# A change to a kernel

A Trainium2 kernel in Tile. Each change is traced through the code before it is run; then its result is given, and at the end why.

## The inputs

The reference program's inputs, by name, type and shape:

~~~text
L0_attn_x: float32 [16, 256, 256]
L0_attn_wq: float32 [256, 256]
L0_attn_wk: float32 [64, 256]
L0_attn_wv: float32 [64, 256]
L0_attn_wo: float32 [256, 256]
L0_ffn_Wr: float32 [8, 256]
L0_ffn_Wg: float32 [8, 256, 128]
L0_ffn_Wu: float32 [8, 256, 128]
L0_ffn_Wd: float32 [8, 128, 256]
L0_ffn_Wg_s: float32 [256, 128]
L0_ffn_Wu_s: float32 [256, 128]
L0_ffn_Wd_s: float32 [128, 256]
L1_attn_qkv_w: float32 [3072, 256]
L1_attn_g_w: float32 [2048, 256]
L1_attn_b_w: float32 [16, 256]
L1_attn_gk_w: float32 [16, 256]
L1_attn_conv_w: float32 [3072, 4]
L1_attn_out_norm_w: float32 [128]
L1_attn_o_w: float32 [256, 2048]
L1_ffn_lut: float32 [16]
L1_ffn_gate_idx: int32 [688, 256]
L1_ffn_up_idx: int32 [688, 256]
L1_ffn_down_idx: int32 [256, 688]
~~~

## The kernel

This version passes the check below. Parts that the changes do not touch are left out, as marked.

~~~python
from contextlib import ExitStack
from itertools import cycle
import numpy as np
import concourse.bass as bass
import concourse.tile as tile
from concourse import mybir
from concourse._compat import with_exitstack
F32 = mybir.dt.float32
I32 = mybir.dt.int32
U8 = mybir.dt.uint8
F16 = mybir.dt.float16
BF16 = mybir.dt.bfloat16
F32R = mybir.dt.float32r
AF = mybir.ActivationFunctionType
ALU = mybir.AluOpType
AX = mybir.AxisListType
PSUM = bass.MemoryType.PSUM
DRAM = bass.MemoryType.DRAM
P = 128
B, S, D = 16, 256, 256
NT = B * S // P
NSB = NT // 4
EPS = 1e-5
# ... lines 24 to 27 left out
G = H1 // KV1
LEVELS = (2, 4, 8, 16, 32)
XS = 2.0**12
WS, NS, OS, HS = 2.0**13, 2.0**10, 20.0, 0.5
PS0_BUFS = {"s": 3, "m": 3, "e": 1, "y": 1}
PS0_ROLE = {"s": "s", "t": "s", "p": "m", "n": "e", "v": "m", "o": "m", "r": "s", "e": "e", "y": "y", "l": "m", "g": "m"}
PS_BUFS = {"pr": 2, "fr": 3, "bk": 3}
INTER1, NLUT = 688, 16
LOOKED_UP = (("gidx", INTER1, D), ("uidx", INTER1, D), ("didx", D, INTER1))
FC = [(i * P, min(P, INTER1 - i * P)) for i in range((INTER1 + P - 1) // P)]
def bcast(ap, axis, n):
    shape = list(ap.shape)
    shape.insert(axis, n)
    return ap.unsqueeze(axis).to_broadcast(shape)
def weave(*parts):
    turns = sorted((lo + (hi - lo) * (k + 0.5) / n, at, g) for at, (g, n, lo, hi) in enumerate((*x, 0, 1)[:4] if len(x) == 2 else x for x in parts) if g is not None for k in range(n))
    for _, _, g in turns:
        next(g, None)
@with_exitstack
def kernel_body(ctx: ExitStack, tc: tile.TileContext, a, out):
    nc = tc.nc
    PE, ACT, DVE, POOL = nc.tensor, nc.scalar, nc.vector, nc.gpsimd
    persist = ctx.enter_context(tc.tile_pool(name="persist", bufs=1))
    dram = ctx.enter_context(tc.tile_pool(name="scratch", bufs=1, space=DRAM))
    psum = None
    ident = persist.tile([P, P], F32, tag="ident", name="ident")
    nc.sync.dma_start(out=ident, in_=a["ident"])
    x = persist.tile([P, NT, D], F32, tag="x", name="x")
    def load_x(tiles):
        nc.sync.dma_start(
            out=x[:, tiles.start : tiles.stop, :],
            in_=a["x"][P * tiles.start : P * tiles.stop, :].rearrange("(n p) d -> p n d", p=P),
        )
    load_x(slice(0, 2))
    neghalf = persist.tile([P, 16], F32, tag="neghalf", name="neghalf")
    POOL.memset(neghalf, -0.5)
    def rsqrt_(t, n):
        POOL.tensor_tensor(t, t, neghalf[:, :n], ALU.pow)
    identh = persist.tile([P, P], F16, tag="identh", name="identh")
    DVE.tensor_copy(identh, ident)
    def normed(pool, name, tiles, xn, scale):
        n = len(tiles)
        st = pool.tile([P, 4, 6], F32, tag="ln_st", name=f"st_{name}", bufs=2)
        mv = pool.tile([P, 4, 2], F32, tag="ln_mv", name=f"mv_{name}", bufs=2)
        rs = pool.tile([P, 4], F32, tag="ln_rs", name=f"rs_{name}", bufs=2)[:, :n]
        for i, t in enumerate(tiles):
            DVE.bn_stats(st[:, i, :], x[:, t, :])
            DVE.bn_aggr(mv[:, i, :], st[:, i, :])
        DVE.tensor_scalar(rs, mv[:, :n, 1], EPS, None, ALU.add)
        rsqrt_(rs, n)
        if scale != 1:
            DVE.tensor_scalar(rs, rs, scale, None, ALU.mult)
        for i, t in enumerate(tiles):
            DVE.tensor_scalar(xn[i], x[:, t, :], mv[:, i, 0:1], rs[:, i : i + 1], ALU.subtract, ALU.mult)
    def halve(pair, src):
        ACT.copy(pair[0], src)
        DVE.tensor_tensor(pair[1], src, pair[0].bitcast(F32) if pair[0].dtype == F32R else pair[0], ALU.subtract)
    def three(ps, l, r):
        todo = [(c, m, n) for c in range(2) for m, n in ((0, 0), (0, 1), (1, 0))]
        for k, (c, m, n) in enumerate(todo):
            PE.matmul(ps, lhsT=l[m][:, c], rhs=r[n][:, c], start=k == 0, stop=k == len(todo) - 1)
    def normed_pair(pool, tiles, tag, bufs, bank, dt=F32R, scale=1):
        n, nm = len(tiles), f"{tag}_{tiles[0]}"
        xn = pool.tile([P, n, D], F32, tag="ln_xn", name=f"xn_{nm}", bufs=1)
        normed(pool, nm, tiles, [xn[:, i] for i in range(n)], scale)
        pair = [pool.tile([P, 2, n * P], dt, tag=f"{tag}{m}", name=f"{tag}{m}_{nm}", bufs=bufs) for m in range(2)]
        cs = 4 // n
        for c0 in range(0, 2, cs):
            pt = bank(f"xnp_{nm}_{c0}").rearrange("p (c t) -> p c t", c=cs)
            for c in range(cs):
                for i in range(n):
                    PE.transpose(pt[:, c, i * P : (i + 1) * P], xn[:, i, (c0 + c) * P : (c0 + c + 1) * P], ident)
            halve([t[:, c0 : c0 + cs] for t in pair], pt)
        return pair
    ones = persist.tile([P, P], F32, tag="ones", name="ones")
    POOL.memset(ones, 1.0)
    def greatest_of(p, bank, ts, name, sizes=()):
        n = len(ts)
        m = p.tile([P, n], F32, tag="mx", name=f"mx_{name}", bufs=2)
        for k, parts in enumerate(ts):
            mk = p.tile([P, len(parts)], F32, tag=f"mk{k}", name=f"mk_{name}_{k}", bufs=2)
            for l, t in enumerate(parts):
                t = t("max")
                DVE.tensor_reduce(mk[:, l : l + 1], t, AX.XY if len(t.shape) == 3 else AX.X, ALU.max, apply_absolute_value=True)
                yield
            DVE.tensor_reduce(m[:, k : k + 1], mk, AX.X, ALU.max)
        for k, size in sizes:
            DVE.tensor_tensor(m[:, k : k + 1], m[:, k : k + 1], size, ALU.mult)
        pm = bank(f"pm_{name}")
        PE.transpose(pm[:n, :P], m, ident)
        mt = p.tile([n, 1], F32, tag="mt", name=f"mt_{name}", bufs=2)
        DVE.tensor_reduce(mt, pm[:n, :P], AX.X, ALU.max)
        diag = p.tile([n, n], F32, tag="diag", name=f"diag_{name}", bufs=2)
        DVE.tensor_scalar(diag, ident[:n, :n], mt[:, 0:1], None, ALU.mult)
        pb = bank(f"pb_{name}")
        PE.matmul(pb[:, :n], lhsT=ones[:n, :], rhs=diag, start=True, stop=True)
        out = p.tile([P, n], F32, tag="most", name=f"most_{name}", bufs=2)
        DVE.tensor_scalar(out, pb[:, :n], 1e-12, None, ALU.max)
        return out
    def scales(p, most, name, bufs=2):
        n = most.shape[-1]
        up, down = (p.tile([P, n], F32, tag=f"{k}_{name[:2]}", name=f"{k}_{name}", bufs=bufs) for k in ("up", "down"))
        DVE.reciprocal(up, most)
        DVE.tensor_scalar(up, up, WS, None, ALU.mult)
        DVE.tensor_scalar(down, most, 1.0 / (WS * NS), None, ALU.mult)
        return up, down
    def split(pair, t, scale):
        ACT.activation(pair[0], t, AF.Copy, scale=scale)
        DVE.scalar_tensor_tensor(pair[1], t, scale, pair[0], ALU.mult, ALU.subtract)
    def now(g):
        while True:
            try:
                next(g)
            except StopIteration as e:
                return e.value
    wl = {k: dram.tile([cols, rows], F32, tag=f"wl_{k}", name=f"wl_{k}") for k, rows, cols in LOOKED_UP}
    def lookups(pool, bank):
        R, L = P // NLUT, 688
        def small(n, shape, dt=F32):
            return pool.tile([P] + shape, dt, tag=f"lk_{n}", name=f"lk_{n}", bufs=1)
        lut, value, entry, rest = small("lut", [1]), small("value", [1]), small("entry", [R]), small("rest", [R])
        nc.sync.dma_start(out=lut, in_=bcast(a["lut"], 1, R).unsqueeze(2))
        nc.sync.dma_start(out=value, in_=a["value"])
        nc.sync.dma_start(out=entry, in_=a["rows8"])
        parts = small("parts", [R, 3], BF16)
        DVE.tensor_scalar(entry, entry, lut[:, 0:1], None, ALU.mult)
        DVE.tensor_copy(parts[:, :, 0], entry)
        DVE.tensor_tensor(rest, entry, parts[:, :, 0], ALU.subtract)
        DVE.tensor_copy(parts[:, :, 1], rest)
        DVE.tensor_tensor(parts[:, :, 2], rest, parts[:, :, 1], ALU.subtract)
        yield
        flat = {}
        for name in wl:
            flat[name] = dram.tile([P, 2 * L], BF16, tag=f"ix_{name}", name=f"ix_{name}")
            src = a[name].rearrange("(p m) -> p m", p=P)
            for at in range(0, 2 * L, L):
                ix = pool.tile([P, L], I32, tag="lk_w", name=f"ix_{name}_{at}", bufs=1)
                xb = pool.tile([P, L], BF16, tag="lk_o", name=f"xb_{name}_{at}")
                nc.sync.dma_start(out=ix, in_=src[:, at : at + L])
                POOL.tensor_copy(xb, ix)
                nc.sync.dma_start(out=flat[name][:, at : at + L], in_=xb)
                yield
        for name, rows, cols in LOOKED_UP:
            n = rows // R
            for c in range(0, cols, P):
                m = min(P, cols - c)
                src = flat[name].rearrange("p m -> (p m)")[c * rows : (c + m) * rows].rearrange("(r m) -> r m", r=R)
                w = pool.tile([P, L], F32, tag="lk_w", name=f"lk_w_{name}_{c}", bufs=1)[:m, :rows].rearrange("p (r n) -> p r n", r=R)
                step = L // m
                for k0 in range(0, n, step):
                    ks = min(step, n - k0)
                    xb = pool.tile([P, L], BF16, tag="lk_x", name=f"xr_{name}_{c}_{k0}")[:, : ks * m]
                    nc.sync.dma_start(out=xb, in_=bcast(src[:, k0 * m : (k0 + ks) * m], 0, NLUT))
                    hot = pool.tile([P, L], BF16, tag="lk_o", name=f"hot_{name}_{c}_{k0}")[:, : ks * m]
                    DVE.tensor_scalar(hot, xb, value[:, 0:1], None, ALU.is_equal)
                    ps = bank(f"lk_{name}_{c}_{k0}")[:m, : ks * R * 3].rearrange("p (k r n) -> p r k n", k=ks, n=3)
                    for k in range(ks):
                        PE.matmul(ps[:, :, k, :], lhsT=hot[:, k * m : (k + 1) * m], rhs=parts, start=True, stop=True)
                    DVE.tensor_reduce(w[:, :, k0 : k0 + ks], ps, AX.X, ALU.add)
                    yield
                nc.sync.dma_start(out=wl[name][c : c + m, :], in_=w.rearrange("p r n -> p (r n)"))
    conv = persist.tile([P, 24, 4], F32, tag="conv", name="conv")
    onw, onw_size, most_conv = (persist.tile([P, 1], F32, tag=n, name=n) for n in ("onw", "onw_size", "most_conv"))
    beta = persist.tile([P, NT, H1], F32, tag="beta", name="beta")
    xd = [[dram.tile([P, 2, 512], F16, tag=f"xd{s}_{n}", name=f"xd{s}_{n}") for n in range(2)] for s in range(NSB)]
    al_d, dc_d = (dram.tile([NT, H1, P], F32, tag=n, name=n) for n in ("al_d", "dc_d"))
    ws = {}
    halves = lambda k, cols=slice(None): [a[k][c * P : (c + 1) * P, cols] for c in range(2)]
    def weights(j, p, one, stage):
        home = persist if j % 2 == 0 else p
        tile = lambda name, shape, dt=F32: home.tile([P] + shape, dt, tag=name, name=f"{name}_{j}", bufs=1)
        sources = lambda name, srcs: [lambda use, n=n, src=src: stage(f"{name}_{use}_{n}", src) for n, src in enumerate(srcs)]
        wqkv = [tile(f"wqkv{n}", [2, (G + 2) * P], F16) for n in range(2)]
        blocks = [(slice(G * j * P, G * (j + 1) * P), slice(0, G * P))]
        blocks += [(slice(at * P, (at + 1) * P), slice(to * P, (to + 1) * P)) for at, to in ((H1 + j, G), (H1 + KV1 + j, G + 1))]
        parts = sources(f"q{j}", [t for cols, _ in blocks for t in halves("qkvT", cols)])
        most = yield from greatest_of(p, one, [parts], f"q_{j}")
        up, down = scales(home, most, f"q_{j}", 1)
        for n, part in enumerate(parts):
            split([w[:, n % 2, blocks[n // 2][1]] for w in wqkv], part("split"), up[:, 0:1])
            yield
        cv = tile("cv", [G + 2, 4])
        for n, (at, to, m) in enumerate(((G * j, 0, G), (H1 + j, G, 1), (H1 + KV1 + j, G + 1, 1))):
            DVE.tensor_scalar(cv[:, to : to + m, :], conv[:, at : at + m, :], down[:, 0:1], None, ALU.mult)
        sv = tile("sv", [2])
        DVE.tensor_tensor(sv[:, 0:1], most[:, 0:1], most_conv, ALU.mult)
        DVE.tensor_scalar(sv[:, 0:1], sv[:, 0:1], 1e-12, 1e12, ALU.max, ALU.min)
        DVE.reciprocal(sv[:, 0:1], sv[:, 0:1])
        DVE.tensor_tensor(sv[:, 1:2], sv[:, 0:1], sv[:, 0:1], ALU.mult)
        DVE.tensor_scalar(sv[:, 1:2], sv[:, 1:2], DK * EPS, None, ALU.mult)
        ws[j] = dict(wqkv=wqkv, cv=cv, sv=sv)
        wg = [tile(f"wga{n}", [2, G * P], F16) for n in range(2)]
        wo = [tile(f"woa{n}", [G, D], F16) for n in range(2)]
        parts = sources(f"g{j}", halves("gT", slice(G * j * P, G * (j + 1) * P)) + [a["oT"][(G * j + h) * P : (G * j + h + 1) * P, :] for h in range(G)])
        most = yield from greatest_of(p, one, [parts[:2], parts[2:]], f"g_{j}", [(1, onw_size)])
        up, down = scales(home, most, f"g_{j}", 1)
        out = tile("outs", [3])
        DVE.tensor_tensor(out[:, 2:3], up[:, 1:2], onw, ALU.mult)
        for n, part in enumerate(parts):
            if n < 2:
                split([w[:, n] for w in wg], part("split"), up[:, 0:1])
            else:
                split([w[:, n - 2] for w in wo], part("split"), out[:, 2:3])
            yield
        DVE.tensor_scalar(out[:, 0:1], up[:, 0:1], OS / WS, None, ALU.mult)
        DVE.scalar_tensor_tensor(out[:, 1:2], down[:, 1:2], NS / OS, most[:, 0:1], ALU.mult, ALU.mult)
        ws[j].update(wg=wg, wo=wo, gdown=down, out=out)
    def gates(p, one):
        nc.sync.dma_start(out=conv, in_=a["conv"].rearrange("(n p) k -> p n k", p=P))
        nc.sync.dma_start(out=onw, in_=a["onw"].unsqueeze(1))
        DVE.scalar_tensor_tensor(onw_size, onw, -1.0, onw, ALU.mult, ALU.max)
        st = p.tile([P, 2, 2 * H1], F32, tag="ga", name="st_bgk", bufs=1)
        nc.sync.dma_start(out=st, in_=a["bgkT"].rearrange("(c p) n -> p c n", p=P))
        most = yield from greatest_of(p, one, [[lambda use: st], [lambda use: conv]], "bg")
        up, down = scales(p, most, "bg", 1)
        DVE.tensor_copy(most_conv, most[:, 1:2])
        bgk = [p.tile([P, 2, 2 * H1], F16, tag=f"bgk{n}", name=f"bgk{n}", bufs=1) for n in range(2)]
        split(bgk, st, up[:, 0:1])
        def of(b):
            xT = normed_pair(p, range(2 * b, 2 * b + 2), "xT3", 1, one, F16, NS)
            for d, t in zip(xd[b // 2], xT):
                nc.sync.dma_start(out=d[:, :, b % 2 * S : b % 2 * S + S], in_=t)
# ... lines 250 to 253 left out
            parts = p.tile([P, 4, 2, 2 * H1], F32, tag="ga", name=f"ga_{b}", bufs=1)
            z, e, l, g = (parts[:, n] for n in range(4))
            g, bt = g[:, :, :H1], beta[:, 2 * b : 2 * b + 2, :]
            DVE.tensor_scalar(z, pz, down[:, 0:1], None, ALU.mult)
            DVE.scalar_tensor_tensor(e, z, -1.0, z, ALU.mult, ALU.min)
            ACT.activation(e, e, AF.Exp)
            DVE.tensor_scalar(l, e, 1.0, None, ALU.add)
            DVE.tensor_scalar(bt, z[:, :, :H1], 0.0, None, ALU.is_ge)
            DVE.tensor_tensor(bt, bt, e[:, :, :H1], ALU.max)
            DVE.reciprocal(l[:, :, :H1], l[:, :, :H1])
            DVE.tensor_tensor(bt, bt, l[:, :, :H1], ALU.mult)
            ACT.activation(l[:, :, H1:], l[:, :, H1:], AF.Ln)
            DVE.scalar_tensor_tensor(g, z[:, :, H1:], 0.0, l[:, :, H1:], ALU.min, ALU.subtract)
            gd = p.tile([P, 2 * H1], F32, tag="gd", name=f"gd_{b}", bufs=1)
            ACT.activation(gd.rearrange("p (i h) -> p i h", i=2), g, AF.Exp, scale=1.0 / 16.0)
            yield
            pa = one(f"gc_{b}")
            PE.transpose(pa[: 2 * H1, :P], gd, ident)
            al, dc = p.tile([2 * H1, 2 * P], F32, tag="al", name=f"al_{b}", bufs=1).rearrange("p (n t) -> n p t", n=2)
# ... lines 273 to 279 left out
    def layer0(l0):
        wpool = l0.enter_context(tc.tile_pool(name="w0", bufs=1))
        p = l0.enter_context(tc.tile_pool(name="a", bufs=2))
        def bank(name, tag, dt=F32):
            return psum.tile([P, 512 if dt == F32 else 1024], dt, tag=PS0_ROLE[tag], name=name, bufs=PS0_BUFS[PS0_ROLE[tag]])
        def load(name, shape, src, queue=nc.scalar):
            t = wpool.tile(list(shape), F32, tag=name, name=f"w_{name}")
            queue.dma_start(out=t, in_=src)
            return t
        def load_pair(name, shape, srcs):
            pair = [wpool.tile([P] + list(shape), F32R, tag=f"{name}{m}", name=f"w_{name}{m}") for m in range(2)]
            for n, (at, src) in enumerate(srcs):
                hi, lo = (at(t) for t in pair)
                st = p.tile([P, 512], F32, tag="e32", name=f"st_{name}_{n}", bufs=3)
                st = st[:, : hi.shape[1] * hi.shape[2]].rearrange("p (c n) -> p c n", c=hi.shape[1])
                nc.sync.dma_start(out=st, in_=src)
                halve((hi, lo), st)
            return pair
        cpn = lambda src: src.rearrange("(c p) n -> p c n", p=P)
        whole = lambda t: t
# ... lines 300 to 302 left out
        for n in ("cmask", "cmaskT"):
            st = p.tile([P, P], F32, tag="t1", name=f"st_{n}", bufs=1)
            nc.sync.dma_start(out=st, in_=a[n])
            mb.append(wpool.tile([P, P], BF16, tag=n, name=f"w_{n}"))
            DVE.tensor_copy(mb[-1], st)
        identb = wpool.tile([P, P], BF16, tag="identb", name="identb")
        DVE.tensor_copy(identb, ident)
        Qt, Kt, V, qd, kd = [], [], [], [], []
        zero, one_ = (p.tile([P, S], BF16, tag=n, name=n, bufs=1) for n in ("zero", "one"))
        POOL.memset(zero, 0.0)
        POOL.memset(one_, 1.0)
        for n in range(3):
            Qt.append(wpool.tile([P, 4, 4, 2, P], BF16, tag=f"Qt{n}", name=f"Qt{n}"))
            Kt.append(wpool.tile([P, 2, 4, S], BF16, tag=f"Kt{n}", name=f"Kt{n}"))
# ... lines 317 to 321 left out
            qd.append(dram.tile([51, 2, 16 * S], BF16, tag=f"qd{n}", name=f"qd{n}"))
            kd.append(dram.tile([6, 8, 2, 2, 4 * S], BF16, tag=f"kd{n}", name=f"kd{n}"))
            nc.sync.dma_start(out=qd[n][48:].rearrange("n f (h t) -> (n f h) t", t=S), in_=zero[:96])
        for n in range(4):
            V.append(wpool.tile([P, 2, KV0, 25], BF16, tag=f"V{n}", name=f"V{n}"))
            POOL.memset(V[n][:, :, :, 0:1], 1.0)
        def prepare(b):
# ... lines 329 to 332 left out
            t1 = p.tile([P, 3, S], F32, tag="t1", name=f"t1_{b}", bufs=1)
            both = p.tile([P, 9 * S // 2], F32, tag="both", name=f"both_{b}", bufs=1)
            t2 = both[:, : 3 * S].rearrange("p (n t) -> p n t", n=3)
            def two(k, n0):
                ps = bank(f"{k}_{b}", "p").rearrange("p (n t) -> p n t", n=2)
                for n in range(2):
                    three(ps[:, n], [t[:, :, (n0 + n) * P : (n0 + n + 1) * P] for t in wqkv], xT)
                return ps
# ... lines 341 to 346 left out
            kv = p.tile([P, S], F32, tag="kv", name=f"kv_{b}", bufs=1)
# ... lines 348 to 372 left out
            vf = p.tile([P, 2, KV0, 8], F32, tag="vf", name=f"vf_{b}", bufs=1)
# ... lines 374 to 380 left out
        def greatest(b):
# ... lines 382 to 388 left out
            nm = p.tile([P, 2, 32], F32, tag="nm", name=f"nm_{b}")
# ... lines 390 to 405 left out
            np_ = p.tile([P, 2, 3, 32], BF16, tag="np", name=f"np_{b}", bufs=1)
            rest = p.tile([P, 2, 32], F32, tag="nr", name=f"nr_{b}", bufs=1)
# ... lines 408 to 414 left out
            nt = p.tile([96, S], BF16, tag="nt", name=f"nt_{b}", bufs=1)
            DVE.tensor_copy(nt, pt[:96, :S])
            nd = dram.tile([96, S], BF16, tag="nd", name=f"nd_{b}", bufs=2)
# ... lines 418 to 422 left out
        def attention(b):
            qt, kt, v = Qt[b % 3], Kt[b % 3], V[b % 4]
            on = p.tile([P, 2, D], F32, tag="on", name=f"on_{b}", bufs=1)
            def weights(g):
                g2, half = g // 2, g % 2
                eh, el = [], []
                for n, (k, i) in enumerate(((0, 0), (0, 1), (1, 1))):
# ... lines 430 to 433 left out
                    e32 = p.tile([P, 4, P], F32, tag="e32", name=f"e32_{b}_{g}_{n}", bufs=3)
                    ACT.activation(e32, ps, AF.Exp, scale=SC0)
                    for name, es in (("eh", eh), ("el", el)):
                        es.append(p.tile([P, 4, P], F16, tag=name, name=f"{name}_{b}_{g}_{n}", bufs=5))
# ... lines 438 to 441 left out
            def values(g, eh, el):
# ... lines 443 to 448 left out
                sums = p.tile([P, 2, 4, 8], F32, tag="sums", name=f"sums_{b}_{g}", bufs=1)
                rinv = p.tile([P, 2, 4], F32, tag="rinv", name=f"rinv_{b}_{g}", bufs=1)
# ... lines 451 to 462 left out
            oT = [p.tile([P, 2, S], F32R, tag=f"oT{m}", name=f"oT{m}_{b}", bufs=1) for m in range(2)]
# ... lines 464 to 475 left out
        def route(b, xT):
            pr = bank(f"pr_{b}", "r")
            three(pr[:NE, :S], wr, xT)
            lT = p.tile([P, S], F32, tag="h", name=f"lT_{b}")[:NE]
# ... lines 480 to 484 left out
            def small(n, w=NE):
                return p.tile([P, 2, w], F32, tag=f"rt_{n}", name=f"rt_{n}_{b}", bufs=1)
# ... lines 487 to 509 left out
            DVE.tensor_tensor(hot[1], hot[1], w2.to_broadcast([P, 2, NE]), ALU.mult)
            DVE.tensor_tensor(cs, cs, hot[1], ALU.add)
            pc = bank(f"pc_{b}", "r")
            for i in range(2):
                PE.transpose(pc[:NE, i * P : (i + 1) * P], cs[:, i, :], ident)
            cT = p.tile([P, S], F32, tag="h", name=f"cT_{b}")[:NE]
            ACT.copy(cT, pc[:NE, :S])
            cd = dram.tile([NE, S], F32, tag="cd", name=f"cd_{b}", bufs=2)
# ... lines 518 to 520 left out
        def ready(b):
            xT = normed_pair(p, range(2 * b, 2 * b + 2), "xT2", 2, lambda n: bank(n, "r"), F16, NS)
            yield
            routed[b] = xT, (yield from route(b, xT))
            yield
        def experts(b):
# ... lines 527 to 530 left out
            def up(e):
                if e < NE:
                    cb = p.tile([P, S], F32, tag="cb", name=f"cb_{b}_{e}", bufs=2)
                    nc.sync.dma_start(out=cb, in_=bcast(comb[e], 0, P))
                pgu = bank(f"pgu_{b}_{e}", "s" if last else "e").rearrange("p (n t) -> p n t", n=2)
                for n, w in enumerate((wg, wu)):
                    three(pgu[:, n], [t[:, e] for t in w], xT)
                h = p.tile([P, S], F32, tag="h", name=f"h_{b}_{e}")
                ACT.activation(h, pgu[:, 0], AF.Tanh, scale=half_down[:, 0:1])
                yield
                DVE.scalar_tensor_tensor(h, h, 1.0, pgu[:, 1], ALU.add, ALU.mult)
                DVE.scalar_tensor_tensor(h, pgu[:, 0], 0.5 * HS / (WS * NS) ** 2, h, ALU.mult, ALU.mult)
                if e < NE:
                    POOL.tensor_tensor(h, h, cb, ALU.mult)
                pair = [p.tile([P, S], F16, tag=f"h{m}", name=f"h{m}_{b}_{e}") for m in range(2)]
                halve(pair, h)
                yield
                return pair
            def down(e, pair):
                for i in range(2):
                    for k, (m, n) in enumerate(((0, 0), (0, 1), (1, 0))):
                        PE.matmul(
                            y[:, i], lhsT=pair[m][:, i * P : (i + 1) * P], rhs=wd[n][:, e, :],
                            start=e == order[0] and i == k == 0, stop=e == order[-1] and i == 1 and k == 2)
            h = yield from up(order[0])
            for n, e in enumerate(order):
                nxt = (yield from up(order[n + 1])) if n < NE else None
                down(e, h)
                h = nxt
                yield
            xs = x[:, 2 * b : 2 * b + 2, :]
            DVE.scalar_tensor_tensor(xs, y, y_down[:, 0:1], xs, ALU.mult, ALU.add)
            yield
        wo = load_pair("wo", [2, D], [(whole, cpn(a["woT"]))])
        iota8 = load("iota8", [P, NE], a["iota8"].unsqueeze(0).to_broadcast([P, NE]))
        def pieces(name, rearr):
            def bring(src):
                def stage(use):
                    t = p.tile([P, 512], F32, tag="e32", name=f"st_{name}_{use}_{src.offset}", bufs=3)
                    t = t[:, : src.shape[1] * src.shape[2]].rearrange("p (c n) -> p c n", c=src.shape[1])
                    nc.sync.dma_start(out=t, in_=src)
                    return t
                return stage
            return [bring(rearr(a[name][e : e + 2])) for e in range(0, NE, 2)] + [bring(rearr(a[f"{name}_s"].unsqueeze(0)))]
# ... lines 575 to 577 left out
        half_down, y_down = (wpool.tile([P, 1], F32, tag=n, name=n) for n in ("half_down", "y_down"))
        experts_down = []
        def pair_of(name, shape):
            return [wpool.tile([P] + shape, F16, tag=f"{name}{m}", name=f"w_{name}{m}") for m in range(2)]
        wg, wu, wd, wr = pair_of("wg", [NE + 1, 2, INTER0]), pair_of("wu", [NE + 1, 2, INTER0]), pair_of("wd", [NE + 1, D]), pair_of("wr", [2, NE])
        def expert_weights():
            most = yield from greatest_of(p, lambda n: bank(n, "r"), srcs + [[lambda use: wr32]], "experts")
            up_, down = scales(wpool, most, "experts", 1)
            experts_down.append(down)
            DVE.tensor_scalar(half_down, down[:, 0:1], 0.5, None, ALU.mult)
            DVE.tensor_tensor(y_down, most[:, 0:1], most[:, 1:2], ALU.mult)
            DVE.scalar_tensor_tensor(y_down, y_down, 1.0 / (HS * WS), most[:, 2:3], ALU.mult, ALU.mult)
            split(wr, wr32, up_[:, 3:4])
            for n in (NE // 2, *range(NE // 2)):
                for k, w in enumerate((wg, wu, wd)):
                    at = [t[:, 2 * n : min(2 * n + 2, NE + 1)] for t in w]
                    split(at if k == 2 else [t.rearrange("p e c n -> p (e c) n") for t in at], srcs[k][n]("split"), up_[:, k : k + 1])
                    yield
        of = []
        def ready_gates():
            of.append((yield from gates(p, lambda n: bank(n, "g"))))
        def to_gates(b):
            yield from of[0](b)
        def stage(name, src):
            t = p.tile([P, 512], F32, tag="e32", name=f"st_{name}", bufs=3)[:, : src.shape[-1]]
            nc.sync.dma_start(out=t, in_=src)
            return t
        STREAMS = ((prepare, 7, -3.4, -2.4), (greatest, 26, -1.7, -0.55), (attention, 34, 0, 0.9), (ready, 5, 1.3, 1.75), (experts, 28, 1.75, 2.65), (to_gates, 3, 2.65, 3.15))
        LOOK, LOAD, EXW, GTW = (120, 1, 16), (26, 5, 16), (31, -2.4, 1), (3, 1, 1.2)
        TAIL = {B - 2: ((1.2, 1.5), (1.5, 2.3), (2.3, 2.6)), B - 1: ((0.95, 1.1), (1.1, 1.9), (1.9, 2.2))}
        at = lambda b, k: TAIL[b][k - 3] if k > 2 and b in TAIL else STREAMS[k][2:]
        weave(*((make(b), n, *(b + t for t in at(b, k))) for b in range(B) for k, (make, n, *_) in enumerate(STREAMS)), (lookups(p, lambda n: bank(n, "l")), *LOOK), (weights(0, p, lambda n: bank(n, "g"), stage), *LOAD), (expert_weights(), *EXW), (ready_gates(), *GTW))
    def attention1(l1):
        gated_delta(tc, l1, a, x, ident, identh, ones, psum, (xd, al_d, dc_d, beta), ws, weights, rsqrt_)
    def ffn(l3):
        wpool = l3.enter_context(tc.tile_pool(name="w3", bufs=1))
        p = l3.enter_context(tc.tile_pool(name="c", bufs=2))
        NF, tags = len(FC), {"g": 2, "u": 2, "y": 2, "t": 2}
        def bank(name, tag):
            return psum.tile([P, 512], F32, tag=tag, name=name, bufs=tags[tag])
        def pairs(name, shape):
            return [wpool.tile([P] + shape, F32R, tag=f"{name}{m}", name=f"{name}{m}") for m in range(2)]
        wg1, wu1, wd1 = pairs("wg1", [2, NF * P]), pairs("wu1", [2, NF * P]), pairs("wd1", [NF, D])
        for pair, k in ((wg1, "gidx"), (wu1, "uidx")):
            for c in range(2):
                t = p.tile([P, NF * P], F32, tag="st", name=f"st_{k}_{c}")
                POOL.memset(t[:, INTER1:], 0.0)
                nc.sync.dma_start(out=t[:, :INTER1], in_=wl[k][c * P : (c + 1) * P, :])
                halve([w[:, c] for w in pair], t)
        t = p.tile([P, NF, D], F32, tag="std", name="std", bufs=1)
        POOL.memset(t[:, NF - 1, :], 0.0)
        for n, (r0, rows) in enumerate(FC):
            nc.sync.dma_start(out=t[:rows, n, :], in_=wl["didx"][r0 : r0 + rows, :])
        halve(wd1, t)
        def up(s, xT, h):
            for n in range(NF):
                pg, pu = bank(f"fg_{s}_{n}", "g"), bank(f"fu_{s}_{n}", "u")
                for ps, w in ((pg, wg1), (pu, wu1)):
                    three(ps, [t[:, :, n * P : (n + 1) * P] for t in w], xT)
                sg = p.tile([P, 512], F32, tag="sg1", name=f"sg1_{s}_{n}", bufs=3)
                ACT.activation(sg, pg, AF.Silu)
                DVE.tensor_tensor(sg, sg, pu, ALU.mult)
                ACT.copy(h[0][:, n, :], sg)
                POOL.tensor_tensor(h[1][:, n, :], sg, h[0][:, n, :].bitcast(F32), ALU.subtract)
                yield
        def down(s, h):
            y = p.tile([P, 4, D], F32, tag="y", name=f"y_{s}")
            for i2 in range(2):
                py = bank(f"fy_{s}_{i2}", "y").rearrange("p (i n) -> p i n", i=2)
                for i in range(2):
                    at = slice((2 * i2 + i) * P, (2 * i2 + i + 1) * P)
                    todo = [(n, m, o) for n in range(NF) for m, o in ((0, 0), (0, 1), (1, 0))]
                    for k, (n, m, o) in enumerate(todo):
                        PE.matmul(py[:, i, :], lhsT=h[m][:, n, at], rhs=wd1[o][:, n, :], start=k == 0, stop=k == len(todo) - 1)
                    if i == 0:
                        yield
                DVE.tensor_tensor(y[:, 2 * i2 : 2 * i2 + 2], x[:, 4 * s + 2 * i2 : 4 * s + 2 * i2 + 2, :], py, ALU.add)
                yield
            nc.sync.dma_start(out=out[512 * s : 512 * (s + 1), :].rearrange("(n p) d -> p n d", p=P), in_=y)
        ahead = lambda s: normed_pair(p, range(4 * s, 4 * s + 4), "xT4", 2, lambda n: bank(n, "t"))
        xT, last = ahead(0), None
        for s in range(NSB):
            now = xT
            h = [p.tile([P, NF, 512], F32R, tag=f"h{m}", name=f"h{m}_{s}") for m in range(2)]
            weave((up(s, now, h), NF), (last, 5))
            xT = ahead(s + 1) if s + 1 < NSB else None
            last = down(s, h)
        for _ in last:
            pass
    for phase in (layer0, attention1, ffn):
        with ExitStack() as stack:
            psum = stack.enter_context(tc.tile_pool(name=f"ps_{phase.__name__}", bufs=1, space=PSUM))
            phase(stack)
def gated_delta(tc, ctx, a, x, ident, identh, ones, psum, made, ws, weights, rsqrt_):
    nc = tc.nc
    PE, ACT, DVE, POOL = nc.tensor, nc.scalar, nc.vector, nc.gpsimd
    xd, al_d, dc_d, beta = made
    wp = ctx.enter_context(tc.tile_pool(name="w2", bufs=1))
    p = ctx.enter_context(tc.tile_pool(name="b", bufs=2))
    def bank(name, tag, dt=F32):
        return psum.tile([P, 512 if dt == F32 else 1024], dt, tag=tag, name=name, bufs=PS_BUFS[tag])
    one = lambda name: bank(name, "pr")
    def const(name, shape=(P, P), dt=F32):
        t = wp.tile(list(shape), dt, tag=name, name=f"c_{name}")
        nc.sync.dma_start(out=t, in_=a[name])
        return t
    nf = p.tile([P, 512], F32, tag="Tf", name="nf", bufs=2)[:, :P]
    nc.sync.dma_start(out=nf, in_=a["nbefore"])
    nbefore = wp.tile([P, P], F16, tag="nbefore", name="nbefore")
    DVE.tensor_copy(nbefore, nf)
    x0 = wp.tile([P, P, 2], F16, tag="x0", name="x0")
    for c in range(2):
        DVE.tensor_scalar(x0[:, :, c], ident, XS, None, ALU.mult)
    nident = wp.tile([P, P], F16, tag="nident", name="nident")
    DVE.tensor_scalar(nident, ident, -XS, None, ALU.mult)
    masks = p.tile([P, 512], F32, tag="Tf", name="masks", bufs=2)[:, :384].rearrange("p (n e) -> p n e", n=6)
    nc.sync.dma_start(out=masks, in_=a["blocks"])
    masks8 = wp.tile([P, 6, 64, 2], U8, tag="masks8", name="masks8")
    for c in range(2):
        DVE.tensor_copy(masks8[:, :, :, c], masks)
    pair1, odd = masks8[:, 0], {s: masks8[:, n + 1] for n, s in enumerate(LEVELS)}
    def three(ps, w, wcols, xs, xcols, flip=False):
        todo = [(c, m, n) for c in range(2) for m, n in ((0, 0), (0, 1), (1, 0))]
        for k, (c, m, n) in enumerate(todo):
            l, r = w[m][:, c, wcols], xs[n][:, c, xcols]
            PE.matmul(ps, lhsT=r if flip else l, rhs=l if flip else r, start=k == 0, stop=k == len(todo) - 1)
    def project(s, j, xT, w, r):
        nm = f"{s}_{j}"
        eq = p.tile([P, 4, G], F32, tag="eq", name=f"eq_{nm}", bufs=3)
        raw, tags = {}, cycle(("pr", "bk") if s == j == 0 else ("pr",))
        for n, ct in (("k", G), ("v", G + 1)) + tuple((h, h) for h in range(G)):
            ps = bank(f"pr_{nm}_{n}", next(tags))
            three(ps, w["wqkv"], slice(ct * P, (ct + 1) * P), xT, slice(0, 512))
            acc = p.tile([P, 512], F32, tag="acc", name=f"acc_{nm}_{n}", bufs=2)
            ACT.activation(acc, ps, AF.Copy, scale=w["cv"][:, ct, 3:4])
            to, frm = acc.rearrange("p (b t) -> p b t", b=2), ps.rearrange("p (b t) -> p b t", b=2)
            yield
            for d in (1, 2, 3):
                DVE.scalar_tensor_tensor(to[:, :, d:], frm[:, :, : S - d], w["cv"][:, ct, 3 - d : 4 - d], to[:, :, d:], ALU.mult, ALU.add)
                yield
            if n in ("k", "v"):
                raw[n] = dst = acc
            else:
                if n == 0:
                    q = p.tile([P, G, 512], F32, tag="q", name=f"q_{nm}")
                    r.update(q=q)
                dst = q[:, n, :]
            ACT.activation(dst, acc, AF.Silu)
            if n not in ("k", "v"):
                q2 = p.tile([P, 512], F32, tag="q2", name=f"q2_{nm}_{n}", bufs=1)
                ACT.activation(q2, dst, AF.Square)
            yield
            if n == "k":
# ... lines 731 to 733 left out
                ss = p.tile([P, 4], F32, tag="kss", name=f"kss_{nm}")
                k2 = p.tile([P, P], F32, tag="sq", name=f"k2_{nm}", bufs=1)
                for i in range(4):
                    ACT.activation(k2, pk[:, i, :], AF.Square, accum_out=ss[:, i : i + 1])
                DVE.tensor_scalar(ss, ss, 1e-6, None, ALU.add)
                rsqrt_(ss, 4)
                k = p.tile([P, 4, P], F32, tag="k", name=f"k_{nm}")
                for i in range(4):
                    ACT.activation(k[:, i, :], pk[:, i, :], AF.Copy, scale=ss[:, i : i + 1])
                r.update(k=k)
                yield
            elif n != "v":
                pq = bank(f"pq_{nm}_{n}", "pr")[:, :4]
                for i in range(4):
                    PE.matmul(pq[:, i : i + 1], lhsT=q2[:, i * P : (i + 1) * P], rhs=ones[:, 0:1], start=True, stop=True)
                DVE.tensor_scalar(eq[:, :, n], pq, 1e-6, w["sv"][:, 1:2], ALU.add, ALU.mult)
                yield
            else:
# ... lines 752 to 754 left out
                v = p.tile([P, 4, P], F32, tag="v", name=f"v_{nm}", bufs=3)
                ACT.activation(v.rearrange("p i d -> p (i d)"), pv, AF.Copy, scale=w["sv"][:, 0:1])
                vh = p.tile([P, 2, P], F16, tag="vh", name=f"vh_{nm}", bufs=3)
                DVE.tensor_copy(vh, v.rearrange("p (b c) d -> p b c d", c=2)[:, :, 0, :])
# ... lines 759 to 761 left out
                kT = p.tile([P, 512], F32, tag="kT", name=f"kT_{nm}")
# ... lines 763 to 767 left out
    def decays(s, j, b, r):
        nm, hs = f"{s}_{j}_{b}", slice(G * j, G * j + G)
        Dm = [p.tile([P, G, P], F32, tag=f"Dm{c}", name=f"Dm{c}_{nm}", bufs=4 + c) for c in range(2)]
# ... lines 771 to 773 left out
        for c in range(2):
            bI = p.tile([P, G, P], F32, tag="bI", name=f"bI_{nm}_{c}")
# ... lines 776 to 779 left out
        end = p.tile([P, G], F32, tag="end", name=f"end_{nm}", bufs=5)
# ... lines 781 to 783 left out
    def front(s, j, b, pr, r):
        nm, A = f"{s}_{j}_{b}", r["A"]
        XT = p.tile([P, G, P, 2], F16, tag="XT", name=f"XT_{nm}", bufs=4)
        POOL.tensor_copy(XT.rearrange("p h t c -> p h (t c)").bitcast(I32), bcast(x0.rearrange("p t c -> p (t c)").bitcast(I32), 1, G))
        cols = lambda c: slice((2 * b + c) * P, (2 * b + c + 1) * P)
# ... lines 789 to 791 left out
        kk = p.tile([P, 2, P], F32, tag="kk", name=f"kkm_{nm}", bufs=1)
        DVE.tensor_tensor(kk, pk, bcast(nbefore, 1, 2), ALU.mult)
        yield
        Th = [p.tile([P, G, P], F16, tag=f"Th{c}", name=f"Th{c}_{nm}", bufs=3 + c) for c in range(2)]
        Tl = [p.tile([P, G, P], F16, tag=f"Tl{c}", name=f"Tl{c}_{nm}", bufs=3 + c) for c in range(2)]
        for c in range(2):
            Tf = p.tile([P, 512], F32, tag="Tf", name=f"Tf_{nm}_{c}", bufs=2).rearrange("p (h t) -> p h t", h=G)
# ... lines 799 to 807 left out
        X = p.tile([P, G, P, 2], F16, tag="X", name=f"X_{nm}")
# ... lines 809 to 811 left out
        for s_ in LEVELS:
# ... lines 813 to 818 left out
            Y = p.tile([P, 2, G, 64], F16, tag="Y", name=f"Y_{nm}_{s_}")
# ... lines 820 to 833 left out
        dB = p.tile([P, G, P], F32, tag="dB", name=f"dB_{nm}", bufs=1)
# ... lines 835 to 837 left out
        py = bank(f"Y_{nm}_64", "fr").rearrange("p (c h n) -> p c h n", c=2, h=G)
# ... lines 839 to 841 left out
        Y = p.tile([P, 2, G, 64], F16, tag="Y", name=f"Y_{nm}_64")
        ACT.activation(Y, py, AF.Copy, scale=XS**-2)
# ... lines 844 to 846 left out
        XF = XT.rearrange("p h t c -> p (h t c)").rearrange("p (c h t) -> p c h t", c=2, h=G)
# ... lines 848 to 861 left out
    def back(s, j, b, pr, xT, w, r):
        nm = f"{s}_{j}_{b}"
        A, XF, Th, Tl, v = r["A"], r["XF"], r["Th"], r["Tl"], pr["v"]
        def ps(n):
            return bank(f"{n}_{nm}", "bk").rearrange("p (h d) -> p h d", h=G)
        def half(n, dt=F32, bufs=1):
            return p.tile([P, G, P], dt, tag=n, name=f"{n}_{nm}", bufs=bufs)
        def per_head(fn):
            for h in range(G):
                fn(h)
        def gate(h2):
            pg = bank(f"g_{nm}_{h2}", "pr").rearrange("p (h t) -> p h t", h=2)
            for h in (h2, h2 + 1):
                three(pg[:, h - h2, :], w["wg"], slice(h * P, (h + 1) * P), xT, slice(b * S, (b + 1) * S))
            ACT.activation(sg[:, h2 : h2 + 2, :], pg, AF.Silu, scale=w["gdown"][:, 0:1])
# ... lines 877 to 895 left out
        f = p.tile([P, 2, G], F32, tag="f", name=f"f_{nm}")
        sq = p.tile([P, P], F32, tag="sq", name=f"sq_{nm}", bufs=1)
        def finish(c, o):
            per_head(lambda h: ACT.activation(sq, o[:, h, :], AF.Square, accum_out=f[:, c, h : h + 1]))
            DVE.scalar_tensor_tensor(f[:, c], f[:, c], 1.0 / DK, pr["eq"][:, 2 * b + c, :], ALU.mult, ALU.add)
            rsqrt_(f[:, c], G)
            O = half(f"O{c}")
            per_head(lambda h: ACT.activation(O[:, h, :], o[:, h, :], AF.Copy, scale=f[:, c, h : h + 1]))
            yield
            return O
        def gated(c, O):
            pt = ps(f"ot{c}")
            per_head(lambda h: PE.transpose(pt[:, h, :], O[:, h, :], ident))
            tc_ = slice(c * P, (c + 1) * P)
            DVE.scalar_tensor_tensor(sg[:, :, tc_], pt, w["out"][:, 0:1], sg[:, :, tc_], ALU.mult, ALU.mult)
            pair = half("gh", F16), half("gl", F16)
            ACT.copy(pair[0], sg[:, :, tc_])
            POOL.tensor_tensor(pair[1], sg[:, :, tc_], pair[0], ALU.subtract)
            return pair
        def add(c, pair):
            py = bank(f"y_{nm}_{c}", "bk")[:, :D]
            todo = [(h, m, n) for h in range(G) for m, n in ((0, 0), (0, 1), (1, 0))]
            for k, (h, m, n) in enumerate(todo):
                PE.matmul(py, lhsT=pair[m][:, h, :], rhs=w["wo"][n][:, h, :], start=k == 0, stop=k == len(todo) - 1)
            xb = x[:, 4 * s + 2 * b + c, :]
            return DVE.scalar_tensor_tensor(xb, py, w["out"][:, 1:2], xb, ALU.mult, ALU.add)
# ... lines 922 to 927 left out
        st = ps("st")
# ... lines 929 to 937 left out
        R, Rh = half("R"), half("Rh", F16)
# ... lines 939 to 942 left out
        sg = p.tile([P, G, S], F32, tag="sg", name=f"sg_{nm}", bufs=1)
# ... lines 944 to 953 left out
        pair = gated(0, O0)
# ... lines 955 to 958 left out
        pair = gated(1, O1)
# ... lines 960 to 965 left out
    def stage(name, src):
        t = p.tile([P, 512], F32, tag="Tf", name=f"st_{name}", bufs=2)[:, : src.shape[-1]]
        nc.sync.dma_start(out=t, in_=src)
        return t
    def projected(n):
        s, j = steps[n]
        xTs[n] = [p.tile([P, 2, 512], F16, tag=f"xT3{m}", name=f"xT3{m}_{s}_{j}", bufs=3) for m in range(2)]
        for d, t in zip(xd[s], xTs[n]):
            nc.sync.dma_start(out=t, in_=d)
        prs[n] = {}
        yield from project(s, j, xTs[n], ws[j], prs[n])
    def unit(make, *more):
        def of(i):
            n, b = units[i]
            s, j = steps[n]
            yield from make(s, j, b, *[m[n] for m in more], *([ws[j]] if make is back else []), rs.setdefault(i, {}))
        return of
    PROJECT, WEIGHTS = (37, -3.03, -1.03), (26, -13, -6)
# ... lines 984 to 989 left out
def _constants():
# ... lines 991 to 993 left out
    turns = [np.repeat(ang.T, 32, axis=0), np.tile(np.repeat(ang.T, 16, axis=0), (2, 1))]
# ... lines 995 to 997 left out
    c = {
# ... lines 999 to 1004 left out
        "rows8": np.tile(np.eye(P // NLUT), (NLUT, 1)).astype(np.float32),
# ... lines 1006 to 1037 left out
def build(arrays):
    import concourse.bacc as bacc
    nc = bacc.Bacc("TRN2", target_bir_lowering=False, num_devices=1)
    aps = {
        k: nc.dram_tensor(f"in_{k}", v.shape, mybir.dt.from_np(v.dtype), kind="ExternalInput").ap() for k, v in arrays.items()
    }
    out = nc.dram_tensor("out_0", (B * S, D), F32, kind="ExternalOutput").ap()
    with tile.TileContext(nc, schedule_with_timeline_sim=True) as tc:
        kernel_body(tc, aps, out)
    return nc
def kernel(**inputs):
    from concourse.bass_utils import run_bass_kernel_spmd
    arrays = _laid_out(inputs)
    nc = build(arrays)
    r = run_bass_kernel_spmd(nc, [{f"in_{k}": v for k, v in arrays.items()}], core_ids=[0])
    return r.results[0]["out_0"].reshape(B, S, D)
~~~

## The check

Each version is built for the chip and then run in the instruction-level simulator with its race detector on. The run must end, and the outputs must be finite and agree with the reference within bounds. A version can fail by a data race, a semaphore race, a deadlock, NaN or inf, wrong values, a read of memory that it has not written, or a refusal by the build. The simulator fills memory that was never written with NaN and refuses most reads of bytes that still belong to an earlier tile. Tile gives a tile its slot at its first write; tiles of one tag take their slots in the order in which the code first writes them, while other ready work may be reordered; a deadlock over slots is found when the kernel is built. The race detector takes semaphore waits and drains, with what follows from them, as order. Queue order serves between TensorE's matmuls and transposes, except in the row-tile case below; on another engine it does not order a compute instruction's write after an earlier compute instruction's read, whatever the distance. It also counts as data races, when nothing orders them, two engines on one PSUM bank and 32-partition quadrant, reads included; two matmuls from different row tiles of one tiling mode into one bank and quadrant; and two Pool instructions in which different Q7 cores both read or both write the same 16 partitions, the cores being counted from each operand's start partition. A wait on an engine's compute instruction covers its earlier compute instructions. Most reads of SBUF or PSUM bytes last written under another tensor's name are refused, padding included.

## Change 1, to the kernel above

~~~diff
--- before.py
+++ after.py
@@ -140,7 +140,8 @@
                 next(g)
             except StopIteration as e:
                 return e.value
-    wl = {k: dram.tile([cols, rows], F32, tag=f"wl_{k}", name=f"wl_{k}") for k, rows, cols in LOOKED_UP}
+    wl = {k: dram.tile([2, cols, rows], F16, tag=f"wl_{k}", name=f"wl_{k}") for k, rows, cols in LOOKED_UP}
+    lut_up, lut_down, gated_up, lut_y = (persist.tile([P, 1], F32, tag=n, name=n) for n in ("lut_up", "lut_down", "gated_up", "lut_y"))
     def lookups(pool, bank):
         R, L = P // NLUT, 688
         def small(n, shape, dt=F32):
@@ -149,7 +150,16 @@
         nc.sync.dma_start(out=lut, in_=bcast(a["lut"], 1, R).unsqueeze(2))
         nc.sync.dma_start(out=value, in_=a["value"])
         nc.sync.dma_start(out=entry, in_=a["rows8"])
-        parts = small("parts", [R, 3], BF16)
+        parts, all_, most = small("parts", [R, 3], BF16), small("all", [NLUT]), small("most", [1])
+        nc.sync.dma_start(out=all_, in_=bcast(a["lut"], 0, P))
+        DVE.tensor_reduce(most, all_, AX.X, ALU.max, apply_absolute_value=True)
+        DVE.tensor_scalar(most, most, 1e-12, None, ALU.max)
+        DVE.reciprocal(lut_up, most)
+        DVE.tensor_scalar(gated_up, lut_up, HS / (WS * NS), None, ALU.mult)
+        DVE.tensor_scalar(lut_up, lut_up, WS, None, ALU.mult)
+        DVE.tensor_scalar(lut_down, most, 1.0 / (WS * NS), None, ALU.mult)
+        DVE.tensor_tensor(lut_y, most, most, ALU.mult)
+        DVE.scalar_tensor_tensor(lut_y, lut_y, 1.0 / (HS * WS), most, ALU.mult, ALU.mult)
         DVE.tensor_scalar(entry, entry, lut[:, 0:1], None, ALU.mult)
         DVE.tensor_copy(parts[:, :, 0], entry)
         DVE.tensor_tensor(rest, entry, parts[:, :, 0], ALU.subtract)
@@ -185,7 +195,11 @@
                         PE.matmul(ps[:, :, k, :], lhsT=hot[:, k * m : (k + 1) * m], rhs=parts, start=True, stop=True)
                     DVE.tensor_reduce(w[:, :, k0 : k0 + ks], ps, AX.X, ALU.add)
                     yield
-                nc.sync.dma_start(out=wl[name][c : c + m, :], in_=w.rearrange("p r n -> p (r n)"))
+                flat_w = w.rearrange("p r n -> p (r n)")
+                pair = [pool.tile([P, L], F16, tag=f"lk_w{h}", name=f"lk_w{h}_{name}_{c}", bufs=1)[:m, :rows] for h in range(2)]
+                split(pair, flat_w, lut_up[:m, 0:1])
+                for h, t in enumerate(pair):
+                    nc.sync.dma_start(out=wl[name][h, c : c + m, :], in_=t)
     conv = persist.tile([P, 24, 4], F32, tag="conv", name="conv")
     onw, onw_size, most_conv = (persist.tile([P, 1], F32, tag=n, name=n) for n in ("onw", "onw_size", "most_conv"))
     beta = persist.tile([P, NT, H1], F32, tag="beta", name="beta")
@@ -616,29 +630,26 @@
         def bank(name, tag):
             return psum.tile([P, 512], F32, tag=tag, name=name, bufs=tags[tag])
         def pairs(name, shape):
-            return [wpool.tile([P] + shape, F32R, tag=f"{name}{m}", name=f"{name}{m}") for m in range(2)]
+            return [wpool.tile([P] + shape, F16, tag=f"{name}{m}", name=f"{name}{m}") for m in range(2)]
         wg1, wu1, wd1 = pairs("wg1", [2, NF * P]), pairs("wu1", [2, NF * P]), pairs("wd1", [NF, D])
-        for pair, k in ((wg1, "gidx"), (wu1, "uidx")):
-            for c in range(2):
-                t = p.tile([P, NF * P], F32, tag="st", name=f"st_{k}_{c}")
-                POOL.memset(t[:, INTER1:], 0.0)
-                nc.sync.dma_start(out=t[:, :INTER1], in_=wl[k][c * P : (c + 1) * P, :])
-                halve([w[:, c] for w in pair], t)
-        t = p.tile([P, NF, D], F32, tag="std", name="std", bufs=1)
-        POOL.memset(t[:, NF - 1, :], 0.0)
-        for n, (r0, rows) in enumerate(FC):
-            nc.sync.dma_start(out=t[:rows, n, :], in_=wl["didx"][r0 : r0 + rows, :])
-        halve(wd1, t)
+        for m in range(2):
+            for w, k in ((wg1, "gidx"), (wu1, "uidx")):
+                POOL.memset(w[m][:, :, INTER1:], 0.0)
+                nc.sync.dma_start(out=w[m][:, :, :INTER1], in_=wl[k][m].rearrange("(c p) n -> p c n", p=P))
+            POOL.memset(wd1[m][:, NF - 1, :], 0.0)
+            whole = INTER1 // P * P
+            nc.sync.dma_start(out=wd1[m][:, : NF - 1, :], in_=wl["didx"][m, :whole].rearrange("(n p) d -> p n d", p=P))
+            nc.sync.dma_start(out=wd1[m][: INTER1 - whole, NF - 1, :], in_=wl["didx"][m, whole:])
         def up(s, xT, h):
             for n in range(NF):
                 pg, pu = bank(f"fg_{s}_{n}", "g"), bank(f"fu_{s}_{n}", "u")
                 for ps, w in ((pg, wg1), (pu, wu1)):
                     three(ps, [t[:, :, n * P : (n + 1) * P] for t in w], xT)
                 sg = p.tile([P, 512], F32, tag="sg1", name=f"sg1_{s}_{n}", bufs=3)
-                ACT.activation(sg, pg, AF.Silu)
-                DVE.tensor_tensor(sg, sg, pu, ALU.mult)
+                ACT.activation(sg, pg, AF.Silu, scale=lut_down[:, 0:1])
+                DVE.scalar_tensor_tensor(sg, sg, gated_up[:, 0:1], pu, ALU.mult, ALU.mult)
                 ACT.copy(h[0][:, n, :], sg)
-                POOL.tensor_tensor(h[1][:, n, :], sg, h[0][:, n, :].bitcast(F32), ALU.subtract)
+                POOL.tensor_tensor(h[1][:, n, :], sg, h[0][:, n, :], ALU.subtract)
                 yield
         def down(s, h):
             y = p.tile([P, 4, D], F32, tag="y", name=f"y_{s}")
@@ -651,14 +662,14 @@
                         PE.matmul(py[:, i, :], lhsT=h[m][:, n, at], rhs=wd1[o][:, n, :], start=k == 0, stop=k == len(todo) - 1)
                     if i == 0:
                         yield
-                DVE.tensor_tensor(y[:, 2 * i2 : 2 * i2 + 2], x[:, 4 * s + 2 * i2 : 4 * s + 2 * i2 + 2, :], py, ALU.add)
+                DVE.scalar_tensor_tensor(y[:, 2 * i2 : 2 * i2 + 2], py, lut_y[:, 0:1], x[:, 4 * s + 2 * i2 : 4 * s + 2 * i2 + 2, :], ALU.mult, ALU.add)
                 yield
             nc.sync.dma_start(out=out[512 * s : 512 * (s + 1), :].rearrange("(n p) d -> p n d", p=P), in_=y)
-        ahead = lambda s: normed_pair(p, range(4 * s, 4 * s + 4), "xT4", 2, lambda n: bank(n, "t"))
+        ahead = lambda s: normed_pair(p, range(4 * s, 4 * s + 4), "xT4", 2, lambda n: bank(n, "t"), F16, NS)
         xT, last = ahead(0), None
         for s in range(NSB):
             now = xT
-            h = [p.tile([P, NF, 512], F32R, tag=f"h{m}", name=f"h{m}_{s}") for m in range(2)]
+            h = [p.tile([P, NF, 512], F16, tag=f"h{m}", name=f"h{m}_{s}") for m in range(2)]
             weave((up(s, now, h), NF), (last, 5))
             xT = ahead(s + 1) if s + 1 < NSB else None
             last = down(s, h)
~~~

### Trace

1. The diff, hunk by hunk.
 - `wl`: each scratch tile goes from `[cols, rows]` F32 to `[2, cols, rows]` F16. Four new persist `[P, 1]` tiles appear: `lut_up, lut_down, gated_up, lut_y`.
 - Head of `lookups`: new tiles `lk_all` and `lk_most`, one DMA, and eight DVE instructions.
 - End of each `c` trip in `lookups`: new tiles `lk_w0`, `lk_w1` (bufs=1), a `split`, and two DMAs in place of one.
 - `ffn` weights: `wg1, wu1, wd1` become F16 and are loaded by DMA directly. Tags `st`, `std` and the `halve` calls go.
 - `up`: Silu gets a scale, the product becomes `scalar_tensor_tensor`, and the bitcast goes.
 - `down`: the residual add gains `lut_y`. `ahead` and `h` become F16, with `NS`.

2. Head of `lookups`. `a["lut"]` is used in `bcast(a["lut"], 1, R).unsqueeze(2)` to fill 128 partitions with R = 8, so it is one-dimensional with 16 entries. `bcast(a["lut"], 0, P)` is then [128, 16], matching `small("all", [NLUT])`. `most` is the maximum magnitude, written in full and clamped at 1e-12. In `DVE.reciprocal(lut_up, most)`, then `gated_up`, then the in-place `lut_up *= WS`, does `gated_up` read 1/most or WS/most? It is written before the in-place line, so it holds HS/(WS·NS·most). All these tiles are tracked by name, and Tile gives DVE its own read-after-write waits. All four persist tiles are written in the generator's first turn, before its first `yield`.

3. The turns of `lookups`: are 120 still enough? No yield was added. One comes first, then 3·2 = 6. For `gidx` and `uidx`, n = 688/8 = 86 and step = 688//128 = 5, giving 18 trips for each of two `c`: 36 each. For `didx`, n = 32: five values of `c` at 7 trips is 35, and c = 640 has m = 48, step = 14, 3 trips. The sum is 1+6+36+36+35+3 = 117, and turn 118 runs the tail with the last `split` and its DMAs. `LOOK` gives 120, so the didx rows 640..687 are written.

4. Shapes at the tail. First trip (gidx, c = 0): `flat_w` is [128, 688], and the pair slices are the same. Middle (didx, c = 128): [128, 256]. Last: [48, 256], with scale `lut_up[:m, 0:1]` = [48, 1]. `ACT.activation(..., AF.Copy, scale=AP)` and the DVE `scalar_tensor_tensor` with F32 and F16 inputs are both fed from partition 0, so there is no quadrant mismatch. The `tensor_reduce` calls have covered n = 86 (17·5+1) or 32 columns in every r, so `flat_w` has no unwritten byte.

5. Slots. `lk_w` has one slot. The next `w` needs it released by the ACT and DVE reads of `split`; previously the DMA held it. `lk_w0` and `lk_w1` have one slot each, released by their DMAs. Can this close a ring? The DMA of trip c depends only on `split` of trip c, whose inputs come from earlier matmuls. The first write of trip c+1 waits on that DMA. All edges run backwards in code order, and nothing older waits for the new slot, so no cycle results. Tags `lk_w`, `lk_w0`, `lk_w1` are distinct, as are names such as `lk_w0_gidx_0` and `lk_w_gidx_0`.

6. Space. Layer 0 gains 2·1376 = 2752 bytes, 64 for `lk_all`, one small tile, and four small persist tiles: about 3 KiB. The layer-0 total cannot be formed, since `prepare`, `attention` and others are partly left out. Persist growth in the gated-delta phase is four padded scalars. The ffn phase shrinks: weights and `h` halve, and `st`, `std` go. Layer 0 remains a small open risk.

7. DRAM to ffn. `wl[k][m].rearrange("(c p) n -> p c n", p=P)` is [128, 2, 688] from 256 rows, the shape of `w[m][:, :, :INTER1]`. Columns 688..767 come from `POOL.memset(w[m][:, :, INTER1:], 0.0)`. For `wd1`, whole = 640: five blocks fill `[:, :5, :]` and 48 rows fill `[:48, 5, :]`. Partitions 48..127 of block 5 keep the memset zeros. Is the DMA onto the memset's bytes ordered? Both name the same tile, so Tile tracks the write after write. Source and destination are both F16, so the Trainium skill's rule that casts need the GpSimd queue (DMA: Bandwidth & Descriptors) does not apply to these `nc.sync` DMAs. Every byte of all six weight tiles has a writer, and all (h, row) pairs of `wl` were written in step 3.

8. Removed block. `halve` on F32 stages gave the F32R pair; the DMA now writes the pair itself. The matmuls wait on DMA and Pool instead of ACT and DVE, by the same tile tracking. Any matmul mixing F16 with F32R? `three` takes `wg1`/`wu1` with `xT`, now F16 through `ahead`; `down` takes `h` and `wd1`, both F16. No mixed pair remains. `normed_pair` with n = 4 has cs = 1. Its transposes stay F32 to F32 in PSUM, and `halve` writes F16 only to SBUF, so no narrow PSUM write appears.

9. Scale algebra. Weights carry WS/most and xT carries NS. Then pg·`lut_down` = g exactly, with the scale applied before Silu. `sg·gated_up·pu` = silu(g)·u·WS·NS/most·HS/(WS·NS·most) = HS·silu(g)·u/most². `py` carries HS·WS/most³. `lut_y` = most²·most/(HS·WS) inverts it. The operand order in `scalar_tensor_tensor(y, py, lut_y, x, mult, add)` gives py·lut_y + x.

10. Does F16 overflow? Weights are at most 8192. A normalised row of 256 has norm at most 16, so xT is at most 16·1024 = 16384. A weight row has norm at most 16·most, so |g| and |u| are at most 256·most, and h is at most 0.5·65536 = 32768, below 65504. The bound is independent of the data. Low parts: a weight near 8192 has a remainder near 4, and xT near 1024 one below 1, both far from subnormals. The dropped low-by-low term is about 2^-22 relative. Accuracy therefore stays near the F32R version.

11. Engine rules in `up` and `down`. `DVE.scalar_tensor_tensor(sg, sg, gated_up, pu)` has one PSUM tensor; the Trainium skill (PSUM) allows at most one and does not count pointer scalars. The `down` form likewise has only `py` in PSUM. `POOL.tensor_tensor(h[1], sg, h[0])` touches SBUF only, all from partition 0, so each Q7 core keeps its own partitions. Padded channels: zero columns of `wg1` give g = 0, silu = 0, h = 0, against zero rows of `wd1`, so nothing leaks in.

12. PSUM. Banks, tags and start flags in ffn are unchanged. Group i = 1 in `py` starts after group i = 0 has ended, so clearing bits harms nothing. Lookup banks keep the same reader.

13. Weighing. No certain fault was met. The riskiest new access is the ffn read of `wl["didx"][m, whole:]`, written only by the last turn of `lookups`; the count of 117 yields against 120 turns closes it. The residual risks are about 3 KiB of layer-0 space whose total cannot be formed, and lesser ones in numerical bounds. The forecast is a pass.

Verdict before the run: it passes the check (chance of passing: 88 in 100).

### Result

The version passed the check. It also gave the right result on a Trainium2 chip.

## Why change 1 passed

A near version read memory that it had not written, or went out of bounds:

~~~text
RuntimeError: Attempt to read data for sbuf tensor lk_w_gidx_128_5141 (id: 827) accessed memory that's potentially conflicting with
  - lk_w_gidx_0_2507 (line 185, id: 414)
~~~

From that version to this one:

~~~diff
--- before.py
+++ after.py
@@ -197,8 +197,8 @@
                     yield
                 flat_w = w.rearrange("p r n -> p (r n)")
-                pair = [pool.tile([P, L], F16, tag=f"lk_w{n}", name=f"lk_w{n}_{name}_{c}", bufs=1)[:m, :rows] for n in range(2)]
+                pair = [pool.tile([P, L], F16, tag=f"lk_w{h}", name=f"lk_w{h}_{name}_{c}", bufs=1)[:m, :rows] for h in range(2)]
                 split(pair, flat_w, lut_up[:m, 0:1])
-                for n, t in enumerate(pair):
-                    nc.sync.dma_start(out=wl[name][n, c : c + m, :], in_=t)
+                for h, t in enumerate(pair):
+                    nc.sync.dma_start(out=wl[name][h, c : c + m, :], in_=t)
     conv = persist.tile([P, 24, 4], F32, tag="conv", name="conv")
     onw, onw_size, most_conv = (persist.tile([P, 1], F32, tag=n, name=n) for n in ("onw", "onw_size", "most_conv"))
~~~

The passing code sets `n = rows // R` once per name, outside `for c in range(0, cols, P)`, and every trip uses it in `range(0, n, step)`. The new code at the end of each `c` trip could most easily break this. Here its loop is `for h, t in enumerate(pair)`, so `n` stays 86 for gidx and uidx and 32 for didx, and the reduces fill all of `w` before `split` reads it.

The near version looped `for n, t in enumerate(pair)`, which leaves `n` at 1. Its comprehension over `n` leaks nothing, because Python scopes that name. At c = 128, `range(0, 1, 5)` gives one trip with ks = 1. The reduce then writes 8 of the 688 columns, one in each of the 8 `r` groups, while `split` reads all 688. The slot is the single `lk_w` slot that held the c = 0 tile. The message names this pair: a read of `lk_w_gidx_128` over bytes still belonging to `lk_w_gidx_0`.

The deciding rules are Python scoping, from the code, and the check's refusal of bytes that still belong to an earlier tile, shown in the message.

The trace in hindsight. Step 4 decided it: it covers n = 86 as 17·5+1 and n = 32, and concludes that `flat_w` has no unwritten byte. It assumed that `n` survives to the next `c`, and never checked the new loop's variable. Step 13 named the DRAM read of didx as riskiest instead, though its count of 117 yields is right.

Step 10 is false in "a weight near 8192 has a remainder near 4": F16 spacing from 4096 to 8192 is 4, so the remainder is at most 2. Its conclusion stands.

The pass settles step 6's doubt about layer-0 space, which rested on left-out lines, and the doubt about numerical bounds for the tested inputs.

To carry over. When a change adds a loop inside an outer Python loop, check whether its variable rebinds a name set before the outer loop and used as a bound in later trips; then recount the bytes written on the second trip.
